# A change to a kernel

A Trainium2 kernel in raw Bass. Each change is traced through the code before it is run; then its result is given, and at the end why.

## The inputs

From the reference program:

~~~python
kernel_name = 'mk_adj_resnorm_d2_adj_r2_ad8b26'
_drawn_inputs = setup_inputs
def setup_inputs(seed: int=0):
    np.random.seed(seed)
    _w = jnp.asarray
    def _rec_inputs():
        import jax
        import jax.numpy as jnp
        _gk = jax.random.key(seed)
        x = -9.806e-05 + 1 * jax.random.normal(jax.random.fold_in(_gk, 1), (4096, 64), jnp.float32)
        _a = jax.random.bernoulli(jax.random.fold_in(_gk, 2), 0.000976562, (4096, 4096))
        _a = jnp.logical_or(_a, jnp.swapaxes(_a, -1, -2))
        _a = jnp.logical_or(_a, jnp.eye(4096, dtype=bool))
        adj = _a.astype(jnp.int32)
        return (x, adj)
    x, adj = _rec_inputs()
    def _L0_gnn_setup():
        import jax, jax.numpy as jnp
        import numpy as np
        ALPHA = 0.2
        NEG_BIG = -9000000000000000.0
        key = jax.random.key(seed)
        k1, k2, k3, k4, k5 = jax.random.split(key, 5)
        N, M, F_in, F_out = (4096, 4096, 64, 64)
        item_embs = jax.random.normal(k1, (N, F_in), dtype=jnp.float32)
        entity_embs = jax.random.normal(k2, (M, F_in), dtype=jnp.float32)
        adj = jax.random.randint(k3, (N, M), 0, 2, dtype=jnp.int32)
        W = jax.random.normal(k4, (F_in, F_out), dtype=jnp.float32)
        a = jax.random.normal(k5, (2 * F_out, 1), dtype=jnp.float32)
        return {'item_embs': item_embs, 'entity_embs': entity_embs, 'adj': adj, 'W': W, 'a': a}
    _L0_gnn_all = _L0_gnn_setup()
    _L0_gnn_in = {k: v for k, v in _L0_gnn_all.items() if k in ('entity_embs', 'W', 'a')}
    del _L0_gnn_all
    def _L1_gnn_setup():
        import jax, jax.numpy as jnp
        import numpy as np
        N = 6144
        IN_C = 64
        OUT_C = 64
        NEG_INF = -1000000000.0
        key = jax.random.key(seed)
        k1, k2, k3, k4 = jax.random.split(key, 4)
        x = jax.random.normal(k1, (N, IN_C), dtype=jnp.float32)
        edge_index = jax.random.randint(k2, (N, N), 0, 2, dtype=jnp.int32)
        weight_w = jax.random.normal(k3, (IN_C, OUT_C), dtype=jnp.float32) * (1.0 / np.sqrt(IN_C))
        weight_a = jax.random.normal(k4, (2 * OUT_C, 1), dtype=jnp.float32) * (1.0 / np.sqrt(OUT_C))
        bias = jnp.zeros((OUT_C,), dtype=jnp.float32)
        return {'x': x, 'edge_index': edge_index, 'weight_w': weight_w, 'weight_a': weight_a, 'bias': bias}
    _L1_gnn_all = _L1_gnn_setup()
    _L1_gnn_in = {k: v for k, v in _L1_gnn_all.items() if k in ('weight_w', 'weight_a', 'bias')}
    del _L1_gnn_all
    return {'x': x, 'adj': adj, 'L0_gnn_entity_embs': _L0_gnn_in['entity_embs'], 'L0_gnn_W': _L0_gnn_in['W'], 'L0_gnn_a': _L0_gnn_in['a'], 'L1_gnn_weight_w': _L1_gnn_in['weight_w'], 'L1_gnn_weight_a': _L1_gnn_in['weight_a'], 'L1_gnn_bias': _L1_gnn_in['bias']}
def setup_inputs(seed=0):
    import zlib
    import numpy as np
    out = dict(_drawn_inputs(seed))
    spreads = {'L1_gnn_bias': (0.0, 0.1)}
    factors = {}
    for name, (base, spread) in spreads.items():
        noise = np.random.default_rng([zlib.crc32(name.encode()), seed]).standard_normal(out[name].shape)
        drawn = base * np.exp(spread * noise) if base else spread * noise
        out[name] = jnp.asarray(drawn.astype(out[name].dtype))
    for name, factor in factors.items():
        out[name] = (out[name] * factor).astype(out[name].dtype)
    return out
~~~

## The kernel

This version passes the check below. Parts that the changes do not touch are left out, as marked.

~~~python
from contextlib import ExitStack
import concourse.bass as bass
from concourse import mybir
F32 = mybir.dt.float32
BF16 = mybir.dt.bfloat16
FP8 = mybir.dt.float8e4
I8 = mybir.dt.int8
I32 = mybir.dt.int32
ALU = mybir.AluOpType
ACT = mybir.ActivationFunctionType
AX = mybir.AxisListType
P = 128
ALPHAS = (0.2, 0.01)
LN_EPS = 1e-5
ONE_AS_INT8, HALF_AS_INT8 = 56.0, 48.0
MASK_MARGIN = 60.0
WIDTHS = ((4, 8, 8, 8, 4), (4, 8, 8, 8, 4))
SEEDS = ((22, 28, 28, 22, 4), (28, 20, 16, 8, 0))
def build(nc, x, adj, E, W0, a0, W1, a1, bias, out):
    N, F = x.shape
    F1 = F + 1
    G = 32
    JT = N // P
    chunks = [(l, sum(w[:c]), w[c]) for l, w in enumerate(WIDTHS) for c in range(len(w))]
    NCH = len(chunks)
    NC = len(WIDTHS[0])
    assert all(sum(w) == JT for w in WIDTHS)
    RT = max(max(w) for w in WIDTHS)
    CW = RT * P
    HALF = N // 2
    Q = 4
    QW = N // Q
    BY_ACT = WIDTHS[0][0] + WIDTHS[0][1]
    AHEAD = 2 * (WIDTHS[0][0] + 1)
    EARLY_J = 10
    SEED_AHEAD = 2
    LAG = 2
    SETUP_AT = 3
    GT = 4
    PB = 3
    ZB = 3
    BANK = 512
    FIRSTS = (0, NC)
    LASTS = (NC - 1, NCH - 1)
    u_scr = nc.dram_tensor("u_row_scratch", [N], BF16, kind="Internal").ap()
    s_scr = nc.dram_tensor("S_rows_scratch", [2, N], F32, kind="Internal").ap()
    with ExitStack() as ctx:
        def sb(name, shape, dt=F32):
            return ctx.enter_context(nc.sbuf_tensor(name, shape, dt))
        def sem(name):
            return ctx.enter_context(nc.semaphore(name))
        v = sb("v", [P, JT, N], FP8)
        v_bytes = v[:, :, :].bitcast(I8)
        adj_in = sb("adj_in", [P, 2, HALF], I32)
        u_row = sb("u_row", [P, N], BF16)
        S_row = sb("S_row", [P, 2, CW])
        Pm = sb("Pm", [P, PB, CW])
        VE = sb("VE", [P, JT, F])
        X = sb("X", [P, JT, F])
        junk = sb("junk", [P, 2, 5 * N // 16], I8)
        D = sb("D", [P, 2, RT, P], BF16)
        identf = sb("identf", [P, P])
        identb = sb("identb", [P, P], BF16)
        o = sb("o", [P, RT, F1])
        tAB = sb("tAB", [P, RT * (F1 + F)])
        tA = tAB[:, 0:RT * F1].rearrange("p (r f) -> p r f", f=F1)
        tB = tAB[:, RT * F1:].rearrange("p (r f) -> p r f", f=F)
        acc_sums = tAB[:, 0:CW // 2]
        acc_dens = tAB[:, CW // 2:CW // 2 + 2 * P]
        wbc = sb("wbc", [P, 4, F])
        bias_bc = sb("bias_bc", [P, F])
        W1d = sb("W1d", [P, P])
        pick = sb("pick", [P, 4])
        ones = sb("ones", [P, G])
        onesb = sb("onesb", [P, P], BF16)
        totW = sb("totW", [P, F1])
        t_col = sb("t_col", [P, JT])
        s_col = sb("s_col", [P, JT])
        S_col = sb("S_col", [P, JT])
        tau_col = sb("tau_col", [P, JT])
        ntau_col = sb("ntau_col", [P, JT])
# ... lines 82 to 97 left out
        acol = sb("acol", [F, 4])
        prod = Pm[:, 0:2, :].rearrange("p a b -> p (a b)").rearrange("p (n f) -> p n f", f=F)
        xprod = S_row[:, :, :].rearrange("p a b -> p (a b)").rearrange("p (n f) -> p n f", f=F)
        arep = tB[0:F, :, :].rearrange("p a b -> p (a b)").rearrange("p (k m) -> p k m", m=P)
        wraw = o[0:F, 0:2, 0:F]
        wT = tA[0:F, 0:2, 0:F]
        wabs = tA[:, 2, 0:F]
        colsum = tA[:, 7, 0:F]
        totrep = tAB[0:F, 0:P]
        zps = ctx.enter_context(nc.psum_tensor("zps", [P, ZB, CW], F32))
        acc = ctx.enter_context(nc.psum_tensor("acc", [P, 2, BANK], F32))
        w_loaded, b_loaded, e_loaded, x_loaded = sem("w_loaded"), sem("b_loaded"), sem("e_loaded"), sem("x_loaded")
        adj_landed = [sem("adj_landed0"), sem("adj_landed1")]
        S_landed = [sem("S_landed0"), sem("S_landed1")]
        u_landed = [sem(f"u_landed{c}") for c in range(NC)]
        scr_written, out_written = sem("scr_written"), sem("out_written")
        memsets, ident_done, bias_set = sem("memsets"), sem("ident_done"), sem("bias_set")
        arep_done, wT_turned, wT_saved = sem("arep_done"), sem("wT_turned"), sem("wT_saved")
        wbc_done, wbc_saved, pick_done = sem("wbc_done"), sem("wbc_saved"), sem("pick_done")
        W1d_loaded = sem("W1d_loaded")
        S_first_written = sem("S_first_written")
        S_first_landed = [sem("S_first_landed0"), sem("S_first_landed1")]
        xprod_done, udiag_done, uspread_done, u_saved = (
            sem(n) for n in ("xprod_done", "udiag_done", "uspread_done", "u_saved"))
        ext_done, g3_done, ebias_done = sem("ext_done"), sem("g3_done"), sem("ebias_done")
        uS_ready, uS_turned, rows_saved = sem("uS_ready"), sem("uS_turned"), sem("rows_saved")
        colsum_done, tot_done, totrep_saved = sem("colsum_done"), sem("tot_done"), sem("totrep_saved")
        totW_done, totW_saved = sem("totW_done"), sem("totW_saved")
        tanh_done, compared, max_done, D_ready = sem("tanh_done"), sem("compared"), sem("max_done"), sem("D_ready")
        turned, z_done, exp_done, pv_done = sem("turned"), sem("z_done"), sem("exp_done"), sem("pv_done")
        seed_done = sem("seed_done")
        acc_saved, proj_done, o_saved = sem("acc_saved"), sem("proj_done"), sem("o_saved")
        flag_added, rden_done, min_done, elu_done = sem("flag_added"), sem("rden_done"), sem("min_done"), sem("elu_done")
        y_done, tot1_done, sq_done, tot2_done = sem("y_done"), sem("tot1_done"), sem("sq_done"), sem("tot2_done")
        rstd_done, new_done = sem("rstd_done"), sem("new_done")
        sprod_done, tprod_done = sem("sprod_done"), sem("tprod_done")
        dve_chain, pool_chain = sem("dve_chain"), sem("pool_chain")
        block = ctx.enter_context(nc.Block())
        def layer(C):
            return chunks[C][0]
        def R(C):
            return chunks[C][2]
        def xcols(C):
            return slice(chunks[C][1], chunks[C][1] + chunks[C][2])
        def rows(C):
            return slice(chunks[C][1] * P, (chunks[C][1] + chunks[C][2]) * P)
        def written(event):
            return 32 * min(event, NC - 1) + 16 * (event == NC)
        def early(q):
            n = chunks[NC - 1][1]
            if q == Q - 1:
                return slice(n * P, N)
            return slice(q * n // (Q - 1) * P, (q + 1) * n // (Q - 1) * P)
        def u_of(q):
            return [c for c in range(NC) if early(q).start < rows(c).stop and rows(c).start < early(q).stop]
        users = []
        for C in range(NCH):
# ... lines 155 to 164 left out
        place = {user: n for n, user in enumerate(users)}
        def buf(what, number):
            return place[what, number] % ZB
        def wait_buf(eng, what, number):
            n = place[what, number]
            if n >= ZB:
                what, number = users[n - ZB]
                eng.wait_ge({"step": exp_done, "sums": o_saved, "rows": rows_saved, "totals": totrep_saved,
                             "totals W": totW_saved, "u": u_saved}[what],
                            {"rows": number + 2, "u": JT // GT + 1}.get(what, number + 1))
        seeded_steps = set()
        for C in range(NCH):
# ... lines 177 to 183 left out
        def seeded(k):
            return k in seeded_steps
        def seeds(k):
            return sum(seeded(i) for i in range(k))
        def wait_v(eng, H):
            if H < 2 * BY_ACT:
                eng.wait_ge(tanh_done, H + 1)
            else:
                eng.wait_ge(compared, H + 1 - 2 * BY_ACT)
        def wait_S(eng, C):
            if C < 2:
                eng.wait_ge(S_first_landed[C], 16)
            else:
                eng.wait_ge(S_landed[C % 2], 16 * (C // 2))
        def group_tiles(C):
            return 2 if R(C) > 4 else 1
        def pieces_before(C):
            return Q * sum(R(c) for c in range(C))
        def u_bank(g):
            z = g // 2 % 2 if g < JT // GT else buf("u", NC - 1)
            return zps[:, z, g % 2 * BANK:(g % 2 + 1) * BANK]
        def udiag(g):
            return D[:, g // 2 % 2, g % 2 * GT:(g % 2 + 1) * GT, :]
        def stored(C):
            return 16 * (C - NC + 1)
        def halves_at(C, J):
            if C + 1 >= NC:
                return []
            first, end = max(AHEAD, 2 * chunks[C + 1][1]), 2 * (chunks[C + 1][1] + R(C + 1))
            return [h for h in range(first, end) if (h - first) * 27 // (end - first) == J]
        def pieces_at(C, J):
            if C + 1 == NC:
                n = (Q - 2) * R(NC)
                return [(i, i % R(NC), i // R(NC)) for i in range(n) if EARLY_J + i * (JT - EARLY_J) // n == J]
            if C + 1 == NCH:
                return []
            n = Q * R(C + 1)
            return [(i, i // Q, i % Q) for i in range(n) if i * 29 // n + 1 == J]
        def chain(eng, sem_, count):
            def link(ins):
                count[0] += 1
                ins.then_inc(sem_, 1)
                eng.wait_ge(sem_, count[0])
            return link
        @block.sync
        def _(sp):
            def load_half(H):
                if H >= 2:
                    wait_v(sp, H - 2)
                sp.dma_start(adj_in[:, H % 2, :], adj[H // 2 * P:(H // 2 + 1) * P, H % 2 * HALF:(H % 2 + 1) * HALF])\
                    .then_inc(adj_landed[H % 2], 16)
            def load_S(C):
                if C >= 2:
                    sp.wait_ge(z_done, JT * (C - 1) - seeds(JT * (C - 1)))
                    sp.wait_ge(seed_done, seeds(JT * (C - 1)))
                sp.dma_start(S_row[:, C % 2, 0:R(C) * P], s_scr[layer(C):layer(C) + 1, rows(C)]
                             .broadcast_to([P, R(C) * P])).then_inc(S_landed[C % 2], 16)
            def store_rows(C):
                sp.wait_ge(rows_saved, C + 2)
                if C < NC - 1:
                    sp.dma_start(u_scr[rows(C)].rearrange("(n m) -> n m", m=P), rowsU[0:R(C), :])\
                        .then_inc(scr_written, 16)
                sp.dma_start(s_scr[1, rows(C)].rearrange("(n m) -> n m", m=P), rowsS[0:R(C), :])\
                    .then_inc(scr_written, 16)
            def load_u(C):
                sp.dma_start(u_row[:, rows(C)], u_scr[rows(C)].rearrange("(one n) -> one n", one=1)
                             .broadcast_to([P, R(C) * P])).then_inc(u_landed[C], 16)
            def store_out(C):
                sp.wait_ge(new_done, C + 1)
                sp.dma_start(out[rows(C), :].rearrange("(r p) f -> p r f", p=P), tB[:, 0:R(C), :])\
                    .then_inc(out_written, 16)
            sp.dma_start(wraw[:, 0, :], W0).then_inc(w_loaded, 16)
            for k in range(2):
                sp.dma_start(acol[:, k:k + 1], a0[k * F:(k + 1) * F, :]).then_inc(w_loaded, 16)
            sp.dma_start(VE[:, :, :], E.rearrange("(n p) f -> p n f", p=P)).then_inc(e_loaded, 16)
            for H in range(AHEAD):
                load_half(H)
# ... lines 261 to 279 left out
                elif NC < C < NCH - 1:
                    load_S(C + 1)
                if C > NC:
                    store_out(C - 1)
            store_out(NCH - 1)
            sp.wait_ge(out_written, stored(NCH - 1))
        def epilogue(eng, ns, link, C, sums=None, squares=None, inverse=None, scores=None):
            n = R(C)
            b3 = [P, n, F]
            xs = X[:, xcols(C), :]
            h, tAf, tBf = o[:, 0:n, 0:F], tA[:, 0:n, 0:F], tB[:, 0:n, :]
            def per_row(t):
                return t.unsqueeze(2).broadcast_to(b3)
            def per_feature(t):
                return t.unsqueeze(1).broadcast_to(b3)
            eng.wait_ge(totW_saved, layer(C) + 1)
            eng.wait_ge(proj_done, C + 1)
            eng.wait_ge(D_ready, C + 1)
            link(ns.tensor_tensor(tA[:, 0:n, :], flag[:, C % 2, 0:n].unsqueeze(2).broadcast_to([P, n, F1]),
                                  totW[:, :].unsqueeze(1).broadcast_to([P, n, F1]), ALU.mult))
            eng.wait_ge(o_saved, C + 1)
            ns.tensor_tensor(o[:, 0:n, :], o[:, 0:n, :], tA[:, 0:n, :], ALU.add).then_inc(flag_added, 1)
            if C in LASTS:
                reciprocal(C)
            eng.wait_ge(rden_done, C + 1)
            link(ns.tensor_tensor(h, h, per_row(rden[:, 0:n]), ALU.mult))
            if C == 0:
                eng.wait_ge(x_loaded, 16)
            link(ns.tensor_tensor(tBf, h, xs, ALU.add))
            if layer(C) == 0:
                ns.tensor_scalar(tAf, tBf, 0.0, -3.0e38, ALU.min, ALU.max).then_inc(min_done, 1)
                eng.wait_ge(min_done, C + 1)
                link(ns.tensor_tensor(tBf, tBf, tAf, ALU.subtract))
                link(ns.tensor_tensor(tBf, tBf, xs, ALU.add))
                eng.wait_ge(elu_done, C + 1)
                link(ns.tensor_scalar(h, h, 1.0, -1.0, ALU.mult, ALU.add))
                ns.tensor_tensor(tBf, tBf, h, ALU.add).then_inc(y_done, 1)
            else:
                if C == NC:
                    eng.wait_ge(b_loaded, 16)
                ns.tensor_tensor(tBf, tBf, per_feature(bias_bc[:, :]), ALU.add).then_inc(y_done, 1)
            if C in LASTS:
                sums(C)
            eng.wait_ge(tot1_done, C + 1)
            link(ns.tensor_scalar(mean[:, 0:n], tot1[:, 0:n], -1.0 / F, 0.0, ALU.mult, ALU.add))
            link(ns.tensor_tensor(tBf, tBf, per_row(mean[:, 0:n]), ALU.add))
            ns.tensor_tensor(tAf, tBf, tBf, ALU.mult).then_inc(sq_done, 1)
            (squares if C in LASTS else inverse)(C)
            eng.wait_ge(rstd_done, C + 1)
            ns.tensor_tensor(xs if layer(C) == 0 else tBf, tBf, per_row(rstd[:, 0:n]), ALU.mult).then_inc(new_done, 1)
            if layer(C) == 0:
                eng.wait_ge(new_done, C + 1)
                ns.tensor_tensor(tAf, xs, per_feature(wbc[:, 2, :]), ALU.mult).then_inc(sprod_done, 1)
                ns.tensor_tensor(tBf, xs, per_feature(wbc[:, 3, :]), ALU.mult).then_inc(tprod_done, 1)
                if C in LASTS:
                    scores(C)
        def reciprocal(C):
            nc.vector.wait_ge(flag_added, C + 1)
            nc.vector.reciprocal(rden[:, 0:R(C)], o[:, 0:R(C), F]).then_inc(rden_done, 1)
        @block.gpsimd
        def _(pool):
            link = chain(pool, pool_chain, [0])
            g = nc.gpsimd
            g.memset(identf[:, :], 0.0).then_inc(ident_done, 1)
            g.memset(W1d[:, :], 0.0).then_inc(memsets, 1)
            g.memset(totW[:, F:F1], float(N)).then_inc(memsets, 1)
            g.memset(ones[:, :], 1.0).then_inc(memsets, 1)
            g.memset(onesb[:, :], 1.0).then_inc(memsets, 1)
            for tiles, byte, value in ((slice(0, BY_ACT), ONE_AS_INT8, 1.0), (slice(BY_ACT, JT), HALF_AS_INT8, 0.5)):
                g.memset(u_unit[:, tiles], 1.0 / byte).then_inc(memsets, 1)
                g.memset(g_unit[:, tiles], 1.0 / value).then_inc(memsets, 1)
            g.memset(mhalf[:, :], -0.5).then_inc(memsets, 1)
            pool.wait_ge(ident_done, 1)
            g.affine_select(out=identf[:, :], in_=identf[:, :], compare_op=ALU.not_equal, fill=1.0,
                            base=0, pattern=[[-1, P]], channel_multiplier=1).then_inc(ident_done, 1)
            def inverse(C):
                pool.wait_ge(tot2_done, C + 1)
                link(g.tensor_scalar(var[:, 0:R(C)], tot2[:, 0:R(C)], 1.0 / F, LN_EPS, ALU.mult, ALU.add))
                g.tensor_tensor(rstd[:, 0:R(C)], var[:, 0:R(C)], mhalf[:, 0:R(C)], ALU.pow).then_inc(rstd_done, 1)
            def extremes(l):
                pool.wait_ge(ext_done, l + 1)
                g.partition_all_reduce(g3[:, :], ext[:, :], P, bass.bass_isa.ReduceOp.max).then_inc(g3_done, 1)
            pool.wait_ge(wbc_saved, 1)
            pool.wait_ge(x_loaded, 16)
            g.tensor_tensor(xprod, X[:, :, :], wbc[:, 0, :].unsqueeze(1).broadcast_to([P, JT, F]), ALU.mult)\
                .then_inc(xprod_done, 1)
            extremes(0)
            pool.wait_ge(rows_saved, 1)
            pool.dma_start(s_scr[0, :].rearrange("(n m) -> n m", m=P), rowsS[:, :]).then_inc(S_first_written, 16)
            pool.wait_ge(S_first_written, 16)
            for C in range(2):
                pool.dma_start(S_row[:, C, 0:R(C) * P], s_scr[0:1, rows(C)].broadcast_to([P, R(C) * P]))\
                    .then_inc(S_first_landed[C], 16)
            pool.wait_ge(memsets, 5)
            for C in range(NCH):
                if C in LASTS:
                    inverse(C)
                else:
                    epilogue(pool, g, link, C, inverse=inverse)
                if C == NC - 1:
                    extremes(1)
        @block.scalar
        def _(act):
            a = nc.scalar
            act.dma_start(wraw[:, 1, :], W1).then_inc(w_loaded, 16)
            for k in range(2):
                act.dma_start(acol[:, 2 + k:3 + k], a1[k * F:(k + 1) * F, :]).then_inc(w_loaded, 16)
            act.dma_start(X[:, :, :], x.rearrange("(n p) f -> p n f", p=P)).then_inc(x_loaded, 16)
            act.wait_ge(memsets, 1)
            for half in range(2):
                act.dma_start(W1d[half * F:(half + 1) * F, half * F:(half + 1) * F], W1).then_inc(W1d_loaded, 16)
            act.dma_start(bias_bc[:, :], bias.rearrange("(one f) -> one f", one=1).broadcast_to([P, F]))\
                .then_inc(b_loaded, 16)
            def convert(H):
                act.wait_ge(adj_landed[H % 2], 16 * (H // 2 + 1))
                a.activation(v[:, H // 2, H % 2 * HALF:(H % 2 + 1) * HALF], adj_in[:, H % 2, :], ACT.Tanh,
                             bias=tanh_bias[:, :], scale=40.0, saturate=False).then_inc(tanh_done, 1)
            def save_rows(C):
                act.wait_ge(uS_turned, C + 2)
                if C:
                    act.wait_ge(scr_written, written(C))
                else:
                    act.wait_ge(S_first_written, 16)
                if C < NC - 1:
                    a.activation(rowsU[0:R(C), :], zps[0:R(C), buf("rows", C), 0:P], ACT.Copy)
                a.activation(rowsS[0:R(C), :], zps[0:R(C), buf("rows", C), BANK:BANK + P], ACT.Copy)\
                    .then_inc(rows_saved, 1)
            def save_u(g, sl):
                act.wait_ge(uspread_done, g + 1)
                a.activation(u_row[:, sl], u_bank(g)[:, 0:sl.stop - sl.start], ACT.Copy).then_inc(u_saved, 1)
            def save_totals(l):
                act.wait_ge(tot_done, l + 1)
                a.activation(totrep, zps[0:F, buf("totals", l), 0:1].broadcast_to([F, P]), ACT.Copy)\
                    .then_inc(totrep_saved, 1)
            def save_totals_W(l):
                act.wait_ge(totW_done, l + 1)
                if l:
                    act.wait_ge(flag_added, NC)
                a.activation(totW[:, 0:F], zps[:, buf("totals W", l), 0:F], ACT.Copy)\
                    .then_inc(totW_saved, 1)
            def save_acc(C):
                act.wait_ge(pv_done, JT * (C + 1))
                if 1 <= C <= NC:
                    act.wait_ge(uS_ready, C + 1)
                if C > NC:
                    act.wait_ge(out_written, stored(C - 1))
                w, n = R(C) // 2 * P, group_tiles(C)
                a.activation(acc_sums[:, 0:w], acc[:, 0, 0:w], ACT.Copy)
                groups = R(C) // n * G
                a.activation(acc_dens[0:groups, 0:n * P], acc[0:groups, 1, 0:n * P], ACT.Copy)\
                    .then_inc(acc_saved, 1)
            def save_o(C):
                act.wait_ge(proj_done, C + 1)
                if C:
                    act.wait_ge(new_done, C)
                h, n = R(C) // 2, group_tiles(C)
                groups = R(C) // n
                z = zps[:, buf("sums", C), :]
                for s in range(2):
                    a.activation(o[:, s * h:(s + 1) * h, 0:F], z[:, 0:h * P]
                                 .rearrange("p (r s f) -> p s r f", s=2, f=F)[:, s], ACT.Copy)
                a.activation(o[:, 0:R(C), F].rearrange("p (q r) -> p r q", r=n),
                             z[:, BANK:BANK + 4 * n].rearrange("p (r q) -> p r q", q=4)[:, :, 0:groups],
                             ACT.Copy).then_inc(o_saved, 1)
            def elu_exp(C):
                act.wait_ge(min_done, C + 1)
                a.activation(o[:, 0:R(C), 0:F], tA[:, 0:R(C), 0:F], ACT.Exp).then_inc(elu_done, 1)
            act.wait_ge(bias_set, 1)
            for H in range(SETUP_AT):
                convert(H)
            for g in range(JT // GT):
                save_u(g, slice(g * GT * P, (g + 1) * GT * P))
            for H in range(SETUP_AT, AHEAD):
                convert(H)
            for C in range(NCH):
                act.wait_ge(ebias_done, 3 * (layer(C) + 1))
                wait_S(act, C)
                for J in range(JT):
                    k = JT * C + J
# ... lines 459 to 474 left out
                    for n in seeds_at.get(k, []):
                        wait_buf(act, "step", n)
                        a.activation(zps[:, buf("step", n), 0:R(C) * P], S_row[:, C % 2, 0:R(C) * P], ACT.Relu,
                                     bias=ntau_col[:, n % JT:n % JT + 1]).then_inc(seed_done, 1)
                    if seeded(k):
                        act.wait_ge(turned, k + 1)
                    else:
                        act.wait_ge(z_done, k + 1 - seeds(k))
                    if k >= PB:
                        act.wait_ge(pv_done, k - PB + 1)
                    a.activation(Pm[:, k % PB, 0:R(C) * P], zps[:, buf("step", k), 0:R(C) * P], ACT.Exp,
                                 bias=ebias[:, int(seeded(k)), J:J + 1])\
                        .then_inc(exp_done, 1)
                if C in LASTS:
                    save_acc(C)
                    save_o(C)
                    if layer(C) == 0:
                        elu_exp(C)
                        act.wait_ge(max_done, pieces_before(NC))
                        save_u(JT // GT, rows(C))
                        save_rows(C)
        @block.vector
        def _(dve):
# ... lines 498 to 506 left out
            for q in range(4):
                last = d.tensor_copy(pick[:, q:q + 1], identf[:, q * G:q * G + 1])
            last.then_inc(pick_done, 1)
            dve.wait_ge(wT_turned, 1)
            d.tensor_copy(wT, zps[0:F, 0:2, 0:F]).then_inc(wT_saved, 1)
            dve.wait_ge(wbc_done, 1)
            d.tensor_copy(wbc[:, :, :], zps[:, 1, BANK:BANK + 4 * F].rearrange("p (k f) -> p k f", f=F))\
# ... lines 514 to 520 left out
            def scalars(l):
# ... lines 522 to 532 left out
                if l == 0:
                    link(d.tensor_scalar(uoff[:, 0:1], g3[:, 1:2], 1.0, None, ALU.add))
                link(d.tensor_tensor(halfR[:, :], g3[:, 0:1], g3[:, 1:2], ALU.add))
                link(d.tensor_scalar(halfR[:, :], halfR[:, :], 0.5, MASK_MARGIN, ALU.mult, ALU.add))
                link(d.tensor_scalar(Alo1[:, :], g3[:, 2:3], -(1.0 - al), None, ALU.mult))
                link(d.scalar_tensor_tensor(Alo2[:, :], g3[:, 0:1], -al, Alo1[:, :], ALU.mult, ALU.add))
                link(d.scalar_tensor_tensor(Alo[:, :], g3[:, 0:1], -1.0, Alo2[:, :], ALU.mult, ALU.min))
                link(d.tensor_tensor(K[:, :], Alo[:, :], halfR[:, :], ALU.subtract))
                if l:
                    dve.wait_ge(exp_done, JT * NC)
                d.tensor_scalar(ntau_col[:, :], t_col[:, :], al - 1.0, None, ALU.mult).then_inc(ebias_done, 1)
                d.tensor_scalar(ebias[:, 0, :], t_col[:, :], al, K[:, 0:1], ALU.mult, ALU.add).then_inc(ebias_done, 1)
                d.tensor_scalar(ebias[:, 1, :], t_col[:, :], K[:, 0:1], None, ALU.add).then_inc(ebias_done, 1)
            def column_totals(l):
                V = (VE, X)[l]
                d.tensor_reduce(colsum, V[:, :, :].rearrange("p n f -> p f n"), AX.X, ALU.add).then_inc(colsum_done, 1)
            def compare(H):
                dve.wait_ge(adj_landed[H % 2], 16 * (H // 2 + 1))
                d.tensor_scalar(v[:, H // 2, H % 2 * HALF:(H % 2 + 1) * HALF], adj_in[:, H % 2, :], 0.0, 0.5,
                                ALU.is_gt, ALU.subtract, saturate=False).then_inc(compared, 1)
            def row_max(C, n, r, q):
                at = pieces_before(C) + n
                rt = chunks[C][1] + r
                cols = slice(q * QW, (q + 1) * QW)
                if layer(C) == 0:
                    wait_v(dve, 2 * rt + q // 2)
                if C == 0:
                    dve.wait_ge(u_saved, (q + 1) * QW // (GT * P))
                if C == NC:
                    cols = early(q)
                    for c in u_of(q):
                        if c < NC - 1:
                            dve.wait_ge(u_landed[c], 16)
                        else:
                            dve.wait_ge(u_saved, JT // GT + 1)
                if at >= 2:
                    dve.wait_ge(max_done, at - 1)
                d.tensor_tensor_reduce(out=junk[:, at % 2, 0:cols.stop - cols.start],
                                       in0=v_bytes[:, rt, cols], in1=u_row[:, cols], scale=1.0, scalar=-3.0e38,
                                       op0=ALU.mult, op1=ALU.max, accum_out=um[:, r, q:q + 1]).then_inc(max_done, 1)
            def diagonals(C):
# ... lines 574 to 588 left out
                for r in range(n):
                    last = d.tensor_scalar(D[:, C % 2, r, :], identb[:, :], g8[:, r:r + 1], None, ALU.mult)
                last.then_inc(D_ready, 1)
            def spread_u(g, u, n):
                if g >= GT:
                    dve.wait_ge(uspread_done, g - GT + 1)
                d.tensor_tensor(udiag(g)[:, 0:n, :], identb[:, :].unsqueeze(1).broadcast_to([P, n, P]),
                                u.unsqueeze(2).broadcast_to([P, n, P]), ALU.mult).then_inc(udiag_done, 1)
            def sums(C):
                dve.wait_ge(y_done, C + 1)
                d.tensor_reduce(tot1[:, 0:R(C)], tB[:, 0:R(C), :], AX.X, ALU.add).then_inc(tot1_done, 1)
            def squares(C):
                dve.wait_ge(sq_done, C + 1)
                d.tensor_reduce(tot2[:, 0:R(C)], tA[:, 0:R(C), 0:F], AX.X, ALU.add).then_inc(tot2_done, 1)
            def scores(C):
                xc = xcols(C)
                dve.wait_ge(sprod_done, C + 1)
                link(d.tensor_reduce(s_col[:, xc], tA[:, 0:R(C), 0:F], AX.X, ALU.add))
                dve.wait_ge(tprod_done, C + 1)
                link(d.tensor_reduce(t_col[:, xc], tB[:, 0:R(C), :], AX.X, ALU.add))
                dve.wait_ge(uS_turned, C + 1)
                d.tensor_scalar(uS[:, 0, 0:R(C)], t_col[:, xc], uoff[:, 1:2], None, ALU.add)
                d.tensor_scalar(uS[:, 1, 0:R(C)], s_col[:, xc], -(1.0 - ALPHAS[1]), None, ALU.mult)\
                    .then_inc(uS_ready, 1)
# ... lines 613 to 616 left out
            dve.wait_ge(uS_turned, 1)
            d.tensor_copy(rowsS[:, :], acc[0:JT, 1, 0:P]).then_inc(rows_saved, 1)
            link(d.scalar_tensor_tensor(wabs, wbc[:, 3, :], -1.0, wbc[:, 3, :], ALU.mult, ALU.max))
            link(d.tensor_reduce(uoff[:, 1:2], wabs, AX.X, ALU.add))
# ... lines 621 to 625 left out
            for C in range(NCH):
                wait_S(dve, C)
                nxt = C + 1
                for J in range(JT):
# ... lines 630 to 639 left out
                    if not seeded(k):
                        dve.wait_ge(turned, k + 1)
                        z = zps[:, buf("step", k), 0:R(C) * P]
                        d.scalar_tensor_tensor(z, S_row[:, C % 2, 0:R(C) * P], tau_col[:, J:J + 1], z,
                                               ALU.max, ALU.add).then_inc(z_done, 1)
                    if J == 1 and C in FIRSTS:
                        column_totals(layer(C))
# ... lines 647 to 666 left out
        def _(pe):
            t = nc.tensor
            pe.wait_ge(w_loaded, 96)
            pe.wait_ge(ident_done, 2)
            for l in range(2):
                last = t.transpose(zps[0:F, l, 0:F], wraw[:, l, :], identf[0:F, 0:F])
            last.then_inc(wT_turned, 1)
            pe.wait_ge(arep_done, 4)
            pe.wait_ge(wT_saved, 1)
            for k in range(4):
                last = t.matmul(zps[:, 1, BANK + k * F:BANK + (k + 1) * F], arep[:, k, :], wT[:, k // 2, :],
                                start=True, stop=True)
            last.then_inc(wbc_done, 1)
            def turn_rows(C):
                pe.wait_ge(uS_ready, C + 2)
                wait_buf(pe, "rows", C)
                z, n = buf("rows", C), R(C)
                if C < NC - 1:
                    t.transpose(zps[0:n, z, 0:P], uS[:, 0, 0:n], identf[:, :])
                t.transpose(zps[0:n, z, BANK:BANK + P], uS[:, 1, 0:n], identf[:, :]).then_inc(uS_turned, 1)
            def spread_u(g, n):
                pe.wait_ge(udiag_done, g + 1)
                if g == JT // GT:
                    wait_buf(pe, "u", NC - 1)
                elif g >= GT:
                    pe.wait_ge(u_saved, g - GT + 1)
                t.matmul(u_bank(g)[:, 0:n * P], onesb[:, :], udiag(g)[:, 0:n, :].rearrange("p n m -> p (n m)"),
                         start=True, stop=True).then_inc(uspread_done, 1)
            def totals(l):
                pe.wait_ge(colsum_done, l + 1)
                wait_buf(pe, "totals", l)
                t.matmul(zps[0:F, buf("totals", l), 0:1], colsum, ones[:, 0:1], start=True, stop=True)\
                    .then_inc(tot_done, 1)
            def totals_W(l):
                pe.wait_ge(totrep_saved, l + 1)
                wait_buf(pe, "totals W", l)
                t.matmul(zps[:, buf("totals W", l), 0:F], totrep, (identf, W1d)[l][0:F, 0:F],
                         start=True, stop=True).then_inc(totW_done, 1)
            def project(C):
                pe.wait_ge(acc_saved, C + 1)
                wait_buf(pe, "sums", C)
                z = buf("sums", C)
                for r in range(R(C) // 2):
                    t.matmul(zps[:, z, r * P:(r + 1) * P], acc_sums[:, r * P:(r + 1) * P],
                             (identf, W1d)[layer(C)][:, :], start=True, stop=True)
                n, groups = group_tiles(C), R(C) // group_tiles(C)
                for r in range(n):
                    last = t.matmul(zps[:, z, BANK + r * 4:BANK + r * 4 + groups],
                                    acc_dens[0:groups * G, r * P:(r + 1) * P], pick[0:groups * G, 0:groups],
                                    start=True, stop=True)
                last.then_inc(proj_done, 1)
            def product(k):
                C, J = k // JT, k % JT
                if J == 0:
                    if C == 0:
                        pe.wait_ge(rows_saved, 1)
                    else:
                        pe.wait_ge(acc_saved, C)
                pe.wait_ge(exp_done, k + 1)
                V, w = (VE, X)[layer(C)], R(C) // 2 * P
                first, end = J == 0, J == JT - 1
                for s in range(2):
                    t.matmul(acc[s * F:(s + 1) * F, 0, 0:w], V[:, J, :], Pm[:, k % PB, s * w:(s + 1) * w],
                             start=first, stop=end)
                w = group_tiles(C) * P
                for q in range(R(C) * P // w):
                    last = t.matmul(acc[q * G:(q + 1) * G, 1, 0:w], ones[:, :],
                                    Pm[:, k % PB, q * w:(q + 1) * w], start=first, stop=end)
                last.then_inc(pv_done, 1)
            pe.wait_ge(uS_ready, 1)
            t.transpose(acc[0:JT, 1, 0:P], uS[:, 1, 0:JT], identf[:, :]).then_inc(uS_turned, 1)
            pe.wait_ge(memsets, 5)
            pe.wait_ge(pick_done, 1)
            pe.wait_ge(W1d_loaded, 32)
            pe.wait_ge(wbc_saved, 1)
            for g in range(JT // GT):
                spread_u(g, GT)
            pe.wait_ge(u_saved, JT // GT)
            for C in range(NCH):
                pe.wait_ge(D_ready, C + 1)
                for J in range(JT):
                    k = JT * C + J
                    if C not in FIRSTS:
                        if J == 4:
                            project(C - 1)
                        if J == 22 and layer(C) == 0:
                            turn_rows(C - 1)
                    elif J == 2:
                        totals(layer(C))
                    elif J == 5:
                        totals_W(layer(C))
                    if seeded(k):
                        pe.wait_ge(seed_done, seeds(k) + 1)
                    else:
                        wait_buf(pe, "step", k)
                    for r in range(R(C)):
                        last = t.matmul(zps[:, buf("step", k), r * P:(r + 1) * P],
                                        v[:, chunks[C][1] + r, J * P:(J + 1) * P], D[:, C % 2, r, :],
                                        start=(r * P % BANK == 0 and not seeded(k)), stop=True,
                                        skip_group_check=True)
                    last.then_inc(turned, 1)
                    if k - LAG >= JT * FIRSTS[layer(C)]:
                        product(k - LAG)
# ... lines 770 to 776 left out
_INS = ["x", "adj", "L0_gnn_entity_embs", "L0_gnn_W", "L0_gnn_a", "L1_gnn_weight_w", "L1_gnn_weight_a", "L1_gnn_bias"]
def kernel(**inputs):
# ... lines 779 to 783 left out
    for name in _INS:
        a = _np.ascontiguousarray(inputs[name])
        arrays[f"in_{name}"] = a
        args.append(nc.dram_tensor(f"in_{name}", a.shape, mybir.dt.from_np(a.dtype), kind="ExternalInput").ap())
    out = nc.dram_tensor("out", inputs["x"].shape, F32, kind="ExternalOutput").ap()
# ... lines 789 to 792 left out
~~~

## The check

Each version is built for the chip and then run in the instruction-level simulator with its race detector on. The run must end, and the outputs must be finite and agree with the reference within bounds. A version can fail by a data race, a semaphore race, a deadlock, NaN or inf, wrong values, a read of memory that it has not written, or a refusal by the build. The simulator fills memory that was never written with NaN and refuses most reads of bytes that still belong to an earlier tile.

## Change 1, to the kernel above

~~~diff
--- before.py
+++ after.py
@@ -15,7 +15,7 @@
 ONE_AS_INT8, HALF_AS_INT8 = 56.0, 48.0
 MASK_MARGIN = 60.0
 WIDTHS = ((4, 8, 8, 8, 4), (4, 8, 8, 8, 4))
-SEEDS = ((22, 28, 28, 22, 4), (28, 20, 16, 8, 0))
+SEEDS = ((22, 28, 28, 22, 4), (28, 18, 18, 10, 0))
 def build(nc, x, adj, E, W0, a0, W1, a1, bias, out):
     N, F = x.shape
     F1 = F + 1
@@ -56,7 +56,7 @@
         S_row = sb("S_row", [P, 2, CW])
         Pm = sb("Pm", [P, PB, CW])
         VE = sb("VE", [P, JT, F])
-        X = sb("X", [P, JT, F])
+        X = sb("X", [P, JT, F1])
         junk = sb("junk", [P, 2, 5 * N // 16], I8)
         D = sb("D", [P, 2, RT, P], BF16)
         identf = sb("identf", [P, P])
@@ -69,7 +69,9 @@
         acc_dens = tAB[:, CW // 2:CW // 2 + 2 * P]
         wbc = sb("wbc", [P, 4, F])
         bias_bc = sb("bias_bc", [P, F])
-        W1d = sb("W1d", [P, P])
+        W1d = sb("W1d", [F, F])
+        W1p = sb("W1p", [P, 2 * F1])
+        W1_first = sb("W1_first", [P, F])
         pick = sb("pick", [P, 4])
         ones = sb("ones", [P, G])
         onesb = sb("onesb", [P, P], BF16)
@@ -114,7 +116,7 @@
         memsets, ident_done, bias_set = sem("memsets"), sem("ident_done"), sem("bias_set")
         arep_done, wT_turned, wT_saved = sem("arep_done"), sem("wT_turned"), sem("wT_saved")
         wbc_done, wbc_saved, pick_done = sem("wbc_done"), sem("wbc_saved"), sem("pick_done")
-        W1d_loaded = sem("W1d_loaded")
+        W1d_loaded, W1p_loaded, W1p_done = sem("W1d_loaded"), sem("W1p_loaded"), sem("W1p_done")
         S_first_written = sem("S_first_written")
         S_first_landed = [sem("S_first_landed0"), sem("S_first_landed1")]
         xprod_done, udiag_done, uspread_done, u_saved = (
@@ -286,7 +288,7 @@
         def epilogue(eng, ns, link, C, sums=None, squares=None, inverse=None, scores=None):
             n = R(C)
             b3 = [P, n, F]
-            xs = X[:, xcols(C), :]
+            xs = X[:, xcols(C), 0:F]
             h, tAf, tBf = o[:, 0:n, 0:F], tA[:, 0:n, 0:F], tB[:, 0:n, :]
             def per_row(t):
                 return t.unsqueeze(2).broadcast_to(b3)
@@ -341,7 +343,7 @@
             link = chain(pool, pool_chain, [0])
             g = nc.gpsimd
             g.memset(identf[:, :], 0.0).then_inc(ident_done, 1)
-            g.memset(W1d[:, :], 0.0).then_inc(memsets, 1)
+            g.memset(W1p[:, :], 0.0).then_inc(memsets, 1)
             g.memset(totW[:, F:F1], float(N)).then_inc(memsets, 1)
             g.memset(ones[:, :], 1.0).then_inc(memsets, 1)
             g.memset(onesb[:, :], 1.0).then_inc(memsets, 1)
@@ -349,6 +351,7 @@
                 g.memset(u_unit[:, tiles], 1.0 / byte).then_inc(memsets, 1)
                 g.memset(g_unit[:, tiles], 1.0 / value).then_inc(memsets, 1)
             g.memset(mhalf[:, :], -0.5).then_inc(memsets, 1)
+            g.memset(X[:, :, F:F1], 1.0).then_inc(memsets, 1)
             pool.wait_ge(ident_done, 1)
             g.affine_select(out=identf[:, :], in_=identf[:, :], compare_op=ALU.not_equal, fill=1.0,
                             base=0, pattern=[[-1, P]], channel_multiplier=1).then_inc(ident_done, 1)
@@ -361,7 +364,7 @@
                 g.partition_all_reduce(g3[:, :], ext[:, :], P, bass.bass_isa.ReduceOp.max).then_inc(g3_done, 1)
             pool.wait_ge(wbc_saved, 1)
             pool.wait_ge(x_loaded, 16)
-            g.tensor_tensor(xprod, X[:, :, :], wbc[:, 0, :].unsqueeze(1).broadcast_to([P, JT, F]), ALU.mult)\
+            g.tensor_tensor(xprod, X[:, :, 0:F], wbc[:, 0, :].unsqueeze(1).broadcast_to([P, JT, F]), ALU.mult)\
                 .then_inc(xprod_done, 1)
             extremes(0)
             pool.wait_ge(rows_saved, 1)
@@ -371,6 +374,12 @@
                 pool.dma_start(S_row[:, C, 0:R(C) * P], s_scr[0:1, rows(C)].broadcast_to([P, R(C) * P]))\
                     .then_inc(S_first_landed[C], 16)
             pool.wait_ge(memsets, 5)
+            pool.wait_ge(W1p_loaded, 48)
+            for half in range(2):
+                at, cols = slice(half * F, half * F + F - 1), slice(half * F1, half * F1 + F)
+                g.tensor_tensor(W1p[at, cols], W1p[at, cols], W1_first[at, :], ALU.subtract).then_inc(W1p_done, 1)
+                g.tensor_copy(W1p[:, half * F1 + F:(half + 1) * F1], identf[:, (half + 1) * F - 1:(half + 1) * F])\
+                    .then_inc(W1p_done, 1)
             for C in range(NCH):
                 if C in LASTS:
                     inverse(C)
@@ -384,10 +393,13 @@
             act.dma_start(wraw[:, 1, :], W1).then_inc(w_loaded, 16)
             for k in range(2):
                 act.dma_start(acol[:, 2 + k:3 + k], a1[k * F:(k + 1) * F, :]).then_inc(w_loaded, 16)
-            act.dma_start(X[:, :, :], x.rearrange("(n p) f -> p n f", p=P)).then_inc(x_loaded, 16)
+            act.dma_start(X[:, :, 0:F], x.rearrange("(n p) f -> p n f", p=P)).then_inc(x_loaded, 16)
             act.wait_ge(memsets, 1)
+            act.dma_start(W1d[:, :], W1).then_inc(W1d_loaded, 16)
             for half in range(2):
-                act.dma_start(W1d[half * F:(half + 1) * F, half * F:(half + 1) * F], W1).then_inc(W1d_loaded, 16)
+                act.dma_start(W1p[half * F:half * F + F - 1, half * F1:half * F1 + F], W1[1:F, :])\
+                    .then_inc(W1p_loaded, 16)
+            act.dma_start(W1_first[:, :], W1[0:1, :].broadcast_to([P, F])).then_inc(W1p_loaded, 16)
             act.dma_start(bias_bc[:, :], bias.rearrange("(one f) -> one f", one=1).broadcast_to([P, F]))\
                 .then_inc(b_loaded, 16)
             def convert(H):
@@ -424,7 +436,10 @@
                 if C > NC:
                     act.wait_ge(out_written, stored(C - 1))
                 w, n = R(C) // 2 * P, group_tiles(C)
-                a.activation(acc_sums[:, 0:w], acc[:, 0, 0:w], ACT.Copy)
+                sums = a.activation(acc_sums[:, 0:w], acc[:, 0, 0:w], ACT.Copy)
+                if layer(C):
+                    sums.then_inc(acc_saved, 1)
+                    return
                 groups = R(C) // n * G
                 a.activation(acc_dens[0:groups, 0:n * P], acc[0:groups, 1, 0:n * P], ACT.Copy)\
                     .then_inc(acc_saved, 1)
@@ -435,6 +450,12 @@
                 h, n = R(C) // 2, group_tiles(C)
                 groups = R(C) // n
                 z = zps[:, buf("sums", C), :]
+                if layer(C):
+                    for s in range(2):
+                        last = a.activation(o[:, s * h:(s + 1) * h, :], z[:, 0:h * 2 * P]
+                                            .rearrange("p (r c) -> p r c", c=2 * P)[:, :, s * F1:(s + 1) * F1], ACT.Copy)
+                    last.then_inc(o_saved, 1)
+                    return
                 for s in range(2):
                     a.activation(o[:, s * h:(s + 1) * h, 0:F], z[:, 0:h * P]
                                  .rearrange("p (r s f) -> p s r f", s=2, f=F)[:, s], ACT.Copy)
@@ -545,7 +566,7 @@
                 d.tensor_scalar(ebias[:, 1, :], t_col[:, :], K[:, 0:1], None, ALU.add).then_inc(ebias_done, 1)
             def column_totals(l):
                 V = (VE, X)[l]
-                d.tensor_reduce(colsum, V[:, :, :].rearrange("p n f -> p f n"), AX.X, ALU.add).then_inc(colsum_done, 1)
+                d.tensor_reduce(colsum, V[:, :, 0:F].rearrange("p n f -> p f n"), AX.X, ALU.add).then_inc(colsum_done, 1)
             def compare(H):
                 dve.wait_ge(adj_landed[H % 2], 16 * (H // 2 + 1))
                 d.tensor_scalar(v[:, H // 2, H % 2 * HALF:(H % 2 + 1) * HALF], adj_in[:, H % 2, :], 0.0, 0.5,
@@ -700,15 +721,22 @@
             def totals_W(l):
                 pe.wait_ge(totrep_saved, l + 1)
                 wait_buf(pe, "totals W", l)
-                t.matmul(zps[:, buf("totals W", l), 0:F], totrep, (identf, W1d)[l][0:F, 0:F],
+                t.matmul(zps[:, buf("totals W", l), 0:F], totrep, (identf[0:F, 0:F], W1d[:, :])[l],
                          start=True, stop=True).then_inc(totW_done, 1)
             def project(C):
                 pe.wait_ge(acc_saved, C + 1)
                 wait_buf(pe, "sums", C)
                 z = buf("sums", C)
+                if layer(C):
+                    pe.wait_ge(W1p_done, 4)
+                    for r in range(R(C) // 2):
+                        last = t.matmul(zps[:, z, r * 2 * P:r * 2 * P + 2 * F1], acc_sums[:, r * P:(r + 1) * P],
+                                        W1p[:, :], start=True, stop=True)
+                    last.then_inc(proj_done, 1)
+                    return
                 for r in range(R(C) // 2):
                     t.matmul(zps[:, z, r * P:(r + 1) * P], acc_sums[:, r * P:(r + 1) * P],
-                             (identf, W1d)[layer(C)][:, :], start=True, stop=True)
+                             identf[:, :], start=True, stop=True)
                 n, groups = group_tiles(C), R(C) // group_tiles(C)
                 for r in range(n):
                     last = t.matmul(zps[:, z, BANK + r * 4:BANK + r * 4 + groups],
@@ -723,11 +751,14 @@
                     else:
                         pe.wait_ge(acc_saved, C)
                 pe.wait_ge(exp_done, k + 1)
-                V, w = (VE, X)[layer(C)], R(C) // 2 * P
+                V, w = (VE[:, J, :], X[:, J, 1:F1])[layer(C)], R(C) // 2 * P
                 first, end = J == 0, J == JT - 1
                 for s in range(2):
-                    t.matmul(acc[s * F:(s + 1) * F, 0, 0:w], V[:, J, :], Pm[:, k % PB, s * w:(s + 1) * w],
-                             start=first, stop=end)
+                    last = t.matmul(acc[s * F:(s + 1) * F, 0, 0:w], V, Pm[:, k % PB, s * w:(s + 1) * w],
+                                    start=first, stop=end)
+                if layer(C):
+                    last.then_inc(pv_done, 1)
+                    return
                 w = group_tiles(C) * P
                 for q in range(R(C) * P // w):
                     last = t.matmul(acc[q * G:(q + 1) * G, 1, 0:w], ones[:, :],
@@ -737,7 +768,8 @@
             t.transpose(acc[0:JT, 1, 0:P], uS[:, 1, 0:JT], identf[:, :]).then_inc(uS_turned, 1)
             pe.wait_ge(memsets, 5)
             pe.wait_ge(pick_done, 1)
-            pe.wait_ge(W1d_loaded, 32)
+            pe.wait_ge(W1d_loaded, 16)
+            pe.wait_ge(memsets, 10)
             pe.wait_ge(wbc_saved, 1)
             for g in range(JT // GT):
                 spread_u(g, GT)
~~~

### Trace

1. Hunks in order.
- `SEEDS`: layer-1 counts become (28, 18, 18, 10, 0); touches `seeded`, `seed_done`, `z_done` counts.
- `X` grows to [P, 32, 65].
- `W1d` shrinks to [64, 64]; new `W1p` [128, 130], `W1_first` [128, 64].
- New semaphores `W1p_loaded`, `W1p_done`.
- `epilogue`: `xs` limited to `0:F`.
- Pool: memset of `W1p` replaces that of `W1d`; new memset of `X[:, :, 64:65]`, tenth increment of `memsets`.
- `xprod` reads `X[:, :, 0:F]`.
- Pool: subtract and copy into `W1p`, four `W1p_done` increments.
- ACT DMAs: `X[:, :, 0:F]`, `W1d`, two into `W1p`, one into `W1_first`.
- `save_acc`, `save_o`: layer-1 branches.
- `column_totals` reads `0:F`.
- `totals_W`, `project`, `product`: new layer-1 operands; `acc` bank 1 unused in layer 1.
- PE: `W1d_loaded` 16, `memsets` 10.

2. Arithmetic of layer 1. `X[:, J, 1:F1]` is 64 columns: features 1..63, then the ones column. Row f' < 63 of each half of `acc[:, 0]` sums p·x[f'+1]; row 63 sums p, the denominator. `W1p` rows 0..62, columns 0..63 hold `W1[f'+1] - W1[0]`. Is feature 0 lost? The `X` that layer 1 reads is `tBf * rstd` after the mean was subtracted, so x0 = -(x1 + ... + x63), and Σ x_f W[f] equals Σ over f ≥ 1 of x_f (W[f] - W[0]). The layer norm printed has no gain or offset, so the identity holds up to fp32 rounding.

3. Denominator column. half 0 copies `identf[:, 63:64]` to `W1p[:, 64:65]`; half 1 copies `identf[:, 127:128]` to `W1p[:, 129:130]`. Partition 63 carries the denominator of half 0, partition 127 that of half 1. Rows 63 and 127 of the weight columns, and the off-diagonal blocks, keep the 0.0 of the memset. The output is [64 values, den, 64 values, den], which `s * F1:(s + 1) * F1` splits correctly.

4. PSUM geometry in `project`. With R = 8, r = 0..3 gives columns 0:130, 256:386, 512:642, 768:898 of a 1024-column slot. None crosses column 512. Each matmul has `start=True, stop=True`; the second one in a bank clears bits, not data, and nothing accumulates afterwards. With R = 4: columns 0:130 and 256:386. `save_o` views `z[:, 0:h * 256]` as (r, 256) and reads columns 0:65 and 65:130 only, all written. Tile s·h + r comes from `Pm` column s·w + r·128, matching `o[:, s * h:(s + 1) * h, :]`. `proj_done`, `o_saved`, `acc_saved` and `pv_done` still rise once per call, so every count downstream is unchanged. `last.then_inc(pv_done, 1)` sits on the last matmul, and the Trainium skill, "TensorE: Matmul & The Clock Gate", states that matmuls complete in program order.

5. Stale written-bits for the seeded steps. A seeded step accumulates with `start=False` onto the Relu seed, which needs the bits of that slot set. `project` clears them in both banks, before and after the change; what differs is which columns it sets again. The choice of seeded steps (lines 177 to 183) and the `users` list are left out, so the effect of the new `SEEDS` cannot be traced here. The printed waits all derive from `seeds(k)`, so their counts follow the constant.

6. `memsets` count: `W1p` 1, `totW` 2, `ones` 3, `onesb` 4, four unit memsets 8, `mhalf` 9, `X` column 10. `pe.wait_ge(memsets, 10)` is the full count and is reachable, as no memset waits on anything. It orders the ones column before the first layer-1 `product`. The DMA into `X[:, :, 0:F]` touches 256 of each 260 bytes; the memset touches the other 4, so the two are disjoint.

7. `act.wait_ge(memsets, 1)` before the DMAs into `W1p`. The first increment in program order is the `W1p` memset, in the position the `W1d` memset held. The DMAs write blocks that the memset zeroed; that wait is the line that orders them, and it is an unchanged line at an unchanged threshold.

8. DMA semaphores. `W1p_loaded` gets 3 × 16 = 48 and is waited at 48, the full count. `W1d_loaded` gets one DMA and is waited at 16; `W1d` is wholly written by it. The 63-partition DMAs start at partitions 0 and 64; fewer DMA engines carry them, and 16 still means all landed. `W1_first` is written on all 128 partitions.

9. New Pool instructions. half 0: `W1p[0:63, 0:64] -= W1_first[0:63, :]`, then a copy to column 64 on all partitions. half 1: `W1p[64:127, 65:129] -= W1_first[64:127, :]`, then a copy to column 129. All operands are fp32 in SBUF, legal for GpSimd. Both inputs of each subtract start on the same partition, 0 or 64. The four writes cover disjoint columns: 0:64, 64, 65:129, 129. No instruction reads what its neighbour wrote. The subtract's inputs come after `pool.wait_ge(W1p_loaded, 48)`; the memset comes before them through `pool.wait_ge(memsets, 5)`.

10. The read of `identf` by the new copies. `identf` is written by `affine_select`, which increments `ident_done` to 2. Pool itself waits only for `ident_done` 1. Is the read ordered? The Trainium skill, "GPSIMD Engine Reference", warns that consecutive Pool instructions are no barrier between Q7 cores, so program order is not relied on here. The chain: `pe.wait_ge(ident_done, 2)`, then the matmuls raising `wbc_done`, then `dve.wait_ge(wbc_done, 1)` and the copy into `wbc`, then `pool.wait_ge(wbc_saved, 1)`. The tail of that copy statement is cut off, but a second printed chain exists: PE's transpose raises `uS_turned`, `d.tensor_copy(rowsS...)` raises `rows_saved`, and `pool.wait_ge(rows_saved, 1)` precedes the new block. The read is ordered.

11. `pe.wait_ge(W1p_done, 4)`: exactly four increments, all before Pool's chunk loop. They depend on ACT's opening DMAs, which wait only for `memsets` 1, so no cycle forms.

12. Dropped accesses. `acc_dens` and `pick` are not used in layer 1; no wait went with them. The epilogue reads `o[:, 0:n, :]` after `o_saved`, and all 65 columns are written. `save_o` overwrites `o[..., F]` after `new_done` C, which follows `rden_done` of chunk C-1. `totals_W` uses the true `W1` on the column totals of all 64 features, as before.

13. Space. Per partition: `X` +128 bytes, `W1d` -256, `W1p` +520, `W1_first` +256: +648 bytes. Printed tensors: v 131072, adj_in 16384, u_row 8192, S_row 8192, Pm 12288, VE 8192, X 8320, junk 2560, D 4096, identf 512, identb 256, o 2080, tAB 4128, wbc 1024, bias_bc 256, W1d 256, W1p 520, W1_first 256, pick 16, ones 128, onesb 256, totW 260, five columns 640, acol 16: 209900. The usable size is about 212992, leaving about 3092 bytes for lines 82 to 97, which are left out, so the total cannot be closed.

14. Weighing. No printed line gives a race, a miscount or a wrong value. The open points are the SBUF margin and the seeded-step selection, both in lines left out. The riskiest new access is Pool's copy out of `identf`, closed by `pool.wait_ge(rows_saved, 1)` behind `pe.wait_ge(ident_done, 2)`; next is PE's read of `W1p`, closed by `pe.wait_ge(W1p_done, 4)`. The forecast is a pass, with a build refusal for space as the main alternative.

Verdict before the run: it passes the check (chance of passing: 66 in 100).

### Result

The version failed with a data race.

~~~text
RaceCondition: Serialization hazard (Pool instruction with Q7 core 4 reading SBUF partitions 64-79 then Pool instruction with Q7 core 0 reading SBUF partitions 64-79): the earlier instruction is Pool instruction #26 and engine Pool is only synchronized with Pool instructions through #20 when the current instruction issues; two Q7 cores both reading, or both writing, the same 16 SBUF partitions at the same time can corrupt data and hang the Pool engine (seen on trn2 hardware). Make the Pool engine wait for the earlier instruction's completion before it issues the current one.
Earlier instruction:
I-269 :  PL TensorCopy out=[dt.float32@W1p_set+64:[[130, 128], [1, 1]]] in=[dt.float32@identf_set+63:[[128, 128], [1, 1]]]  update:S[W1p_done]++1
Current instruction:
I-270 :  PL TensorTensor out=[dt.float32@W1p_set+8385:[[130, 63], [1, 64]]] in=[dt.float32@W1p_set+8385:[[130, 63], [1, 64]], dt.float32@W1_first_set+4096:[[64, 63], [1, 64]]] op=AluOpType.subtract  update:S[W1p_done]++1
~~~

## Trying a fix

The message names Pool's `tensor_copy` of half 0 (#26) as the earlier instruction and the subtract of half 1 as the current one. Q7 cores are counted from an operand's start partition. The copy starts at partition 0, so core 4 reads `identf` on partitions 64-79. The subtract starts at 64, so core 0 reads `W1p` and `W1_first` there. Pool is synchronized only through #20, so both cores may read at once. The line `at, cols = slice(half * F, ...)` set this off; step 9 checked only data overlap. The same slip recurs between half 1's subtract and its own copy. With the four instructions in this order, a repair makes Pool wait for completion at both places. `W1p_done` already counts these four instructions in order, so no new semaphore is needed.

~~~diff
--- before.py
+++ after.py
@@ -379,6 +379,8 @@
                 at, cols = slice(half * F, half * F + F - 1), slice(half * F1, half * F1 + F)
                 g.tensor_tensor(W1p[at, cols], W1p[at, cols], W1_first[at, :], ALU.subtract).then_inc(W1p_done, 1)
+                pool.wait_ge(W1p_done, 2 * half + 1)
                 g.tensor_copy(W1p[:, half * F1 + F:(half + 1) * F1], identf[:, (half + 1) * F - 1:(half + 1) * F])\
                     .then_inc(W1p_done, 1)
+                pool.wait_ge(W1p_done, 2 * half + 2)
             for C in range(NCH):
                 if C in LASTS:
~~~

Pool now waits for 1, 2, 3 and 4 on `W1p_done`, each reached by instructions already issued, so both changes of start partition fall behind a completed instruction. PE's wait for 4 keeps its count, no cycle forms and no space is added. The chunk loop's Pool operands start at partition 0 again, after the wait for 4. The remaining risk is the new `SEEDS` selection in left-out lines, which the early stop could have hidden; a pass is likely. Chance of passing: 85 in 100.

The patched version passed the check.

The run confirms the cause and shows no second fault; the patched version was not run on a chip. The waits for 2 and 3 are real ordering and cure the fault. Those for 1 and 4 add order not needed: their neighbours all start at partition 0. The try's "step 9 checked only data overlap" is too narrow: it also noted "legal for GpSimd" and the start partitions.

## Why change 1 failed

The deciding rule comes from the message: two Q7 cores must not both read, or both write, the same 16 partitions at once, even where they share no bytes. Before the change, every printed Pool compute instruction started at partition 0, so each group of 16 partitions kept one core, which works in order. The message reports possible corruption and hangs of the Pool engine, seen on trn2.

The trace in hindsight. Step 9 went wrong. It noted "Both inputs of each subtract start on the same partition, 0 or 64", then closed on "The four writes cover disjoint columns" and "No instruction reads what its neighbour wrote". For ordering between Pool neighbours it took byte overlap as the only hazard, and never asked which Q7 core serves which partitions.

Step 10 cited the no-barrier warning but applied it only to `identf`. Step 14's "No printed line gives a race" is therefore false. The copy out of `identf` that it called riskiest is the earlier of the two racing instructions, but the waits that it named order only the read of what `affine_select` wrote.

Step 5's "`project` clears them in both banks, before and after the change" is also false for the layer-1 chunks with `R(C)` of 4. There the new `project` writes only columns 0:130 and 256:386, all in the first bank, whereas the old one also wrote the denominators at `BANK`. The patched version keeps this and passed. The counts 10, 48 and 4 and the total 209900 recount correctly.

To carry over. When a change adds a GpSimd compute instruction with an operand that starts at another partition than an operand of another GpSimd instruction, so that different Q7 cores both read, or both write, the same 16 partitions, check that a completion wait stands between the two instructions. Disjoint columns do not close the hazard.
